# A change to a kernel

A Trainium2 kernel in raw Bass. Each change is traced through the code before it is run; then its result is given, and at the end why.

## The inputs

The reference program's inputs, by name, type and shape:

~~~text
L0_attn_x: float32 [16, 512, 128]
L0_attn_basis: float32 [128, 128]
L0_attn_q_coeffs: float32 [32, 128]
L0_attn_k_coeffs: float32 [32, 128]
L0_attn_v_coeffs: float32 [32, 128]
L0_attn_o_coeffs: float32 [32, 128]
L0_attn_decay_logit: float32 []
L0_attn_out_scale: float32 []
L0_ffn_router_w: float32 [128, 4]
L0_ffn_router_b: float32 [4]
L0_ffn_load_balancer: float32 [4]
L0_ffn_sw_w1: float32 [128, 512]
L0_ffn_sw_w3: float32 [128, 512]
L0_ffn_sw_w2: float32 [512, 128]
L0_ffn_me_eq_w: float32 [128, 128]
L0_ffn_me_eq_b: float32 [128]
L0_ffn_me_wv: float32 [128, 128]
L0_ffn_me_bv: float32 [128]
L0_ffn_me_wo: float32 [128, 128]
L0_ffn_me_bo: float32 [128]
L0_ffn_me_c1w: float32 [128, 256]
L0_ffn_me_c1b: float32 [256]
L0_ffn_me_c2w: float32 [256, 128]
L0_ffn_me_c2b: float32 [128]
L0_ffn_ce_syn_w: float32 [128, 128]
L0_ffn_ce_syn_b: float32 [128]
L0_ffn_ce_wv: float32 [128, 128]
L0_ffn_ce_bv: float32 [128]
L0_ffn_ce_wo: float32 [128, 128]
L0_ffn_ce_bo: float32 [128]
L0_ffn_ce_n1g: float32 [128]
L0_ffn_ce_n1b: float32 [128]
L0_ffn_ce_f1w: float32 [128, 256]
L0_ffn_ce_f1b: float32 [256]
L0_ffn_ce_f2w: float32 [256, 128]
L0_ffn_ce_f2b: float32 [128]
L0_ffn_ce_n2g: float32 [128]
L0_ffn_ce_n2b: float32 [128]
L0_ffn_ce_gen_w: float32 [128, 128]
L0_ffn_ce_gen_b: float32 [128]
L0_ffn_ml_w1: float32 [128, 512]
L0_ffn_ml_b1: float32 [512]
L0_ffn_ml_w2: float32 [512, 128]
L0_ffn_ml_b2: float32 [128]
~~~

## The kernel

This version passes the check below. Parts that the changes do not touch are left out, as marked.

~~~python
from contextlib import ExitStack
import concourse.bass as bass
from concourse import mybir
F32 = mybir.dt.float32
F32R = mybir.dt.float32r
I32 = mybir.dt.int32
ALU = mybir.AluOpType
ACT = mybir.ActivationFunctionType
AX = mybir.AxisListType
P = 128
GROUPS = 16
T = 512
NT = T // P
PAIRS = GROUPS // 2
C = 32
E = 4
I = 512
EPS = 1e-5
DMA_INC = 16
LOADS = [
    [("ce_x0", P + 1), ("ce_wv", P), ("ce_wo", P)],
    [("basisT", P), ("qkT", 4 * C), ("vcT", C), ("ocT", C), ("router", E)],
# ... lines 23 to 27 left out
COL, LOAD_OF, SPAN = {}, {}, []
# ... lines 29 to 36 left out
WCOLS = _at
VECS = ["me_bv", "me_bo", "me_c1b0", "me_c1b1", "ce_bv", "ce_bo", "n1g", "n1b", "f1b0", "f1b1", "f2b",
        "n2g", "n2b", "ml_b10", "ml_b11", "ml_b12", "ml_b13", "ml_b2"]
ROWS = {"gen_b": (0, P), "router_b": (P, E), "balancer": (P + E, E), "decay_logit": (P + 2 * E, 1),
        "out_scale": (P + 2 * E + 1, 1), "me_c2b": (P + 2 * E + 2, P)}
RCOLS = 2 * (P + E + 1)
# ... lines 43 to 46 left out
SCOLS = _at
WEIGHT_SPLITS = [(SPLIT["w1"], "sw_w1", 2 * I), (SPLIT["ml"], "ml_w1", I + 2 * P), (SPLIT["f2"], "f2w", 2 * P + I)]
FIRST_SPLITS = 2
EX_BANK = {3: 0, 0: 1, 2: 1, 1: 0}
LOGW = P + E
TOKW = LOGW + 2 * C
B = 32
BEHIND = NT - 1
SWAPS = P // B
ZEROTH = BEHIND * P - 1
DIAGONALS = ZEROTH + 1 + 2 * P
UNITS = ["tok0", "tok1", "tok2", "tok3", "a0", "b0", "c0", "c1", "c2", "c3", "st", "sc",
         "a1", "b1", "f1_0", "f1_1", "a2", "b2", "a3", "b3", "e3", "f2", "m0", "m1"]
NU = len(UNITS)
BANKS = 4
assert 2 * NU % BANKS == 0
class Group:
    def __init__(self, pair, off):
        self.pair, self.off = pair, off
        self.par = off % 2
    def next(self):
        return Group(self.pair, self.off + 1)
    def prev(self):
        return Group(self.pair, self.off - 1)
    def count(self, per, n):
        return self.pair * (2 * per) + (self.off * per + n)
    def half(self, per, n):
        return self.pair * per + (self.off // 2 * per + n)
    def index(self):
        return self.pair * 2 + self.off
    def bank(self, unit):
        return (NU * self.off + UNITS.index(unit)) % BANKS
    def uses_before(self, unit):
        return self.pair * (2 * NU // BANKS) + (NU * self.off + UNITS.index(unit)) // BANKS
def two_more(g):
    return not (isinstance(g.pair, int) and g.pair == PAIRS - 1)
def wait(eng, sem, value):
    if not isinstance(value, int) or value > 0:
        eng.wait_ge(sem, value)
def build(nc: bass.Bass, x: bass.AP, weights: bass.AP, vecs: bass.AP, rows: bass.AP, out: bass.AP):
    with ExitStack() as ctx:
        def sb(name, shape, dt=F32):
            return ctx.enter_context(nc.sbuf_tensor(name, shape, dt))
        def sem(name):
            return ctx.enter_context(nc.semaphore(name))
        W = sb("W", [P, WCOLS])
        VEC = sb("VEC", [P, len(VECS)])
        ROW = sb("ROW", [P, RCOLS])
        WH = sb("WH", [P, SCOLS], F32R)
        WL = sb("WL", [P, SCOLS], F32R)
        TH = sb("TH", [P, TOKW], F32R)
        TL = sb("TL", [P, TOKW], F32R)
# ... lines 99 to 104 left out
        earlier = sb("earlier", [P, E, E])
# ... lines 106 to 115 left out
        X = [sb(f"X{k}", [P, NT, P]) for k in range(2)]
        OUT = [sb(f"OUT{k}", [P, NT, P]) for k in range(2)]
# ... lines 118 to 128 left out
        Q = sb("Q", [3 * C, T], F32R)
        K = sb("K", [3 * C, T], F32R)
# ... lines 131 to 138 left out
        e3b = sb("e3b", [P, NT, P])
        e3t = sb("e3t", [P, NT, P])
        ub = sb("ub", [P, NT, P])
        ut = sb("ut", [P, NT, P])
        bias1, bias2 = (sb(name, [P, NT, P]) for name in ("bias1", "bias2"))
        h2 = sb("h2", [P, T])
        h2h = sb("h2h", [P, T], F32R)
        h2l = sb("h2l", [P, T], F32R)
# ... lines 147 to 149 left out
        negmean = {k: sb(f"negmean_{k}", [P, NT]) for k in "xc"}
        veps = {k: sb(f"veps_{k}", [P, NT]) for k in "xcu"}
        rstd = {k: sb(f"rstd_{k}", [P, NT]) for k in "xcu"}
        more = sb("more", [P, NT, E, E])
        lean = sb("lean", [P, NT, E])
        tlean = sb("tlean", [P, NT, E])
        half = sb("half", [P, NT, E])
        coef = [sb(f"coef{k}", [P, NT, E]) for k in range(2)]
# ... lines 158 to 162 left out
        gen_s = sb("gen_s", [P, P])
        bcast = sb("bcast", [P, 3, P])
        pr = sb("pr", [P, NT, P])
        gate = sb("gate", [P, 4, T])
        S = [ctx.enter_context(nc.psum_tensor(f"S{b}", [P, T], F32)) for b in range(BANKS)]
        TR = ctx.enter_context(nc.psum_tensor("TR", [P, T], F32))
        EX = [ctx.enter_context(nc.psum_tensor(f"EX{b}", [P, NT, P], F32)) for b in range(2)]
        ATT = ctx.enter_context(nc.psum_tensor("ATT", [P, NT, P], F32))
        LAST1 = [EX[EX_BANK[0]][:, 0, :], EX[EX_BANK[3]][:, 0, :], ATT[:, 0, :], S[0][:, 0:P]]
        qk_bank = ATT[:, :, :].rearrange("p t n -> p (t n)")
        turning = [nc.dram_tensor(f"turning{n}", (P, NT, P), F32, kind="Internal").ap() for n in range(3)]
# ... lines 174 to 201 left out
        e3_kept = sem("e3_kept")
# ... lines 203 to 222 left out
        lean_ready = sem("lean_ready")
        tlean_ready = sem("tlean_ready")
# ... lines 225 to 228 left out
        hid_low = sem("hid_low")
        u_stats = sem("u_stats")
        u_rstd = sem("u_rstd")
        ex_ready = [sem(f"ex_ready{e}") for e in range(E)]
        ex_taken = [sem(f"ex_taken{e}") for e in range(E)]
        biases_added = sem("biases_added")
        route_step = sem("route_step")
        hid3_high = sem("hid3_high")
        hid3_low = sem("hid3_low")
        e3_swapped = sem("e3_swapped")
        u_kept = sem("u_kept")
        u_swapped = sem("u_swapped")
        u_whole = sem("u_whole")
        u_scaled = sem("u_scaled")
        u_turned = sem("u_turned")
        u_read = sem("u_read")
        last_tile = sem("last_tile")
# ... lines 246 to 248 left out
        def w(name, first=0, width=None):
            at, full = COL[name]
            return W[:, at + first:at + first + (full if width is None else width)]
        def vec(name):
            n = VECS.index(name)
            return VEC[:, n:n + 1]
        def row(name):
            at, width = ROWS[name]
            return ROW[:, at:at + width]
        ALL = [S[0], S[1], S[2], S[3], EX[0], EX[1], ATT]
        flat = [b[:, :] if len(b.shape) == 2 else b[:, :, :].rearrange("p t n -> p (t n)") for b in ALL]
        FIRST = ["ce1", "oT", "qkv", "ce", "ce_b"]
        MM = FIRST + ["me1", "gen", "me2", "gen_b", "me", "me_b"]
        TAKEN = [name for name in MM if name not in ("ce1", "oT")]
        SETUP_EX = {"me1": 1, "gen": 0, "me2": 1, "gen_b": 0, "me": 1, "me_b": 1}
        bank_of = [n % len(ALL) if n < len(FIRST) else ALL.index(EX[SETUP_EX[MM[n]]]) for n in range(len(MM))]
        def prod(name, rows_=P, cols=P):
            if name == "me_b":
                return flat[bank_of[MM.index("me")]][:, 2 * P:2 * P + 2]
            return flat[bank_of[MM.index(name)]][0:rows_, 0:cols]
        block = ctx.enter_context(nc.Block())
        def turns(eng, turn, tail):
            turn(Group(0, 0), True, False)
            turn(Group(0, 1), False, False)
            with eng.Fori(1, PAIRS - 1) as i:
                turn(Group(i, 0), False, False)
                turn(Group(i, 1), False, False)
            turn(Group(PAIRS - 1, 0), False, False)
            turn(Group(PAIRS - 1, 1), False, True)
            tail(Group(PAIRS - 1, 1))
        @block.sync
        def _(sp):
            def load_x(g):
                sp.dma_start(X[g.par][:, :, :], x[g.index()].rearrange("(t p) h -> p t h", p=P)) \
                    .then_inc(x_loaded[g.par], DMA_INC)
            load_x(Group(0, 0))
            for n, (a, b) in enumerate(SPAN):
                sp.dma_start(W[:, a:b], weights[:, a:b]).then_inc(w_loaded[n], DMA_INC)
            load_x(Group(0, 1))
            for name in ("gen_b", "me_c2b"):
                at, width = ROWS[name]
                sp.dma_start(row(name), rows[0:1, at:at + width].broadcast_to([P, width])) \
                    .then_inc(bias_rows_loaded, DMA_INC)
            sp.wait_ge(decay_step, DECAY_STEPS)
            diagonals = falling[:, :]
            source, start = diagonals.tensor, diagonals.offset + ZEROTH
# ... lines 295 to 298 left out
            for n in range(BEHIND):
                sp.dma_start(reach[n * C:(n + 1) * C, :], bass.AP(source, start - (P - 1) - n * P,
                                                                  [diagonals.ap[0], [0, C], [1, BEHIND * P]])) \
                    .then_inc(mask_loaded, DMA_INC)
            def swap_back(dst, way, done):
                for j in range(SWAPS):
                    sp.dma_start(dst[j * B:(j + 1) * B, :, :].rearrange("p t (i q) -> p t i q", q=B),
                                 bass.AP(way.tensor, way.offset + j * B, [[T, B], [P, NT], [B * T, P // B], [1, B]])) \
                        .then_inc(done, DMA_INC)
            def swap_x(g):
                sp.wait_ge(x_normed, g.count(NT, NT))
                sp.dma_start(turning[0], xn[:, :, :]).then_inc(x_kept, DMA_INC)
                sp.wait_ge(x_kept, g.prev().count(DMA_INC, DMA_INC))
                swap_back(xb, turning[0], x_swapped)
            def swap_e3_and_u(g):
                b = g.bank("e3")
                sp.wait_ge(released[b], g.uses_before("e3") + 1)
                sp.dma_start(turning[1], e3T[:, :, :]).then_inc(e3_kept, DMA_INC)
                b = g.bank("f2")
                sp.wait_ge(released[b], g.uses_before("f2") + 1)
                sp.dma_start(turning[2], u[:, :].rearrange("p (t n) -> p t n", t=NT)).then_inc(u_kept, DMA_INC)
                sp.wait_ge(u_kept, g.count(DMA_INC, DMA_INC))
                swap_back(ub, turning[2], u_swapped)
                sp.wait_ge(e3_kept, g.count(DMA_INC, DMA_INC))
                swap_back(e3b, turning[1], e3_swapped)
            def store(g):
                sp.wait_ge(ex_taken[3], g.count(1, 1))
                sp.dma_start(out[g.index()].rearrange("(t p) h -> p t h", p=P), OUT[g.par][:, :, :]) \
                    .then_inc(out_stored[g.par], DMA_INC)
            def turn(g, first, last):
                if not first:
                    swap_e3_and_u(g.prev())
                if not last:
                    swap_x(g.next())
                if two_more(g):
                    sp.wait_ge(att_added, g.count(1, 1))
                    load_x(Group(g.pair, g.off + 2))
                if not first:
                    store(g.prev())
            def last_store(g):
                half = NT // 2
                for n in range(2):
                    sp.wait_ge(last_mixed, (n + 1) * half)
                    sp.dma_start(out[g.index()].rearrange("(t p) h -> p t h", p=P)[:, n * half:(n + 1) * half, :],
                                 OUT[g.par][:, n * half:(n + 1) * half, :]).then_inc(out_stored[g.par], DMA_INC)
            turns(sp, turn, last_store)
            for k in range(2):
                sp.wait_ge(out_stored[k], DMA_INC * (PAIRS + k))
        @block.gpsimd
        def _(pool):
            steps = [0]
            def const(ins):
                steps[0] += 1
                ins.then_inc(pool_const, 1)
                pool.wait_ge(pool_const, steps[0])
# ... lines 354 to 364 left out
            def root(k):
                pool.tensor_tensor(veps[k][:, :], mv[k][:, :, 1], eps4[:, :], ALU.add)
                pool.tensor_tensor(negmean[k][:, :], mv[k][:, :, 0], minus1[:, :], ALU.mult)
                pool.drain()
                return pool.tensor_tensor(rstd[k][:, :], veps[k][:, :], nhalf[:, :], ALU.pow)
            def norm(k, src, dst, done):
                root(k)
                pool.drain()
                for t in range(NT):
                    pool.tensor_scalar(dst[:, t, :], src[:, t, 0:P], negmean[k][:, t:t + 1], rstd[k][:, t:t + 1],
                                       ALU.add, ALU.mult).then_inc(done, 1)
            def norm_x(g):
                pool.wait_ge(x_stats, g.count(1, 1))
                norm("x", X[g.par], xn, x_normed)
            pool.wait_ge(x_stats, 1)
            root("x").then_inc(first_root, 1)
            def low_weights(splits):
                for n in splits:
                    first_col, name, width = WEIGHT_SPLITS[n]
                    pool.wait_ge(split_high, n + 1)
                    src = w(name, 0, width)
                    cols = slice(first_col, first_col + width)
                    pool.tensor_tensor(WL[:, cols], src, WH[:, cols], ALU.subtract).then_inc(split_low, 1)
            pool.wait_ge(x_normed, NT)
            low_weights(range(FIRST_SPLITS))
            def turn(g, first, last):
                pool.wait_ge(c_stats, g.count(1, 1))
                norm("c", pl, n1, c_normed)
                if first:
                    low_weights(range(FIRST_SPLITS, len(WEIGHT_SPLITS)))
                    norm_x(g.next())
                if not first:
                    root_u(g.prev())
                for j in range(4):
                    pool.wait_ge(hid3_high, g.count(4, j + 1))
                    pool.tensor_tensor(hid3l[:, j, :], hid[3][:, j, :], hid3h[:, j, :], ALU.subtract) \
                        .then_inc(hid3_low, 1)
                pool.wait_ge(hid_high, g.count(1, 1))
                for j in range(2):
                    pool.tensor_tensor(hidl[:, j, :], hid[2][:, j, :], hidh[:, j, :], ALU.subtract) \
                        .then_inc(hid_low, 1)
                add_biases(g, first)
                if two_more(g):
                    norm_x(Group(g.pair, g.off + 2))
            def add_biases(g, first):
                if first:
                    pool.wait_ge(bias_rows_loaded, 2 * DMA_INC)
                    pool.wait_ge(setup_took, TAKEN.index("gen_b") + 1)
                pool.wait_ge(att_added, g.count(1, 1))
                pool.wait_ge(route_step, g.count(ROUTE_STEPS, ROUTE_STEPS))
                wide = [P, NT, P]
                pool.tensor_tensor(bias1[:, :, :], row("me_c2b").unsqueeze(1).broadcast_to(wide),
                                   coef[g.par][:, :, 1:2].broadcast_to(wide), ALU.mult)
                pool.tensor_tensor(bias2[:, :, :], gen_bias[:, :].unsqueeze(1).broadcast_to(wide),
                                   coef[g.par][:, :, 2:3].broadcast_to(wide), ALU.mult)
                pool.drain()
                pool.tensor_tensor(bias1[:, :, :], bias1[:, :, :], bias2[:, :, :], ALU.add)
                pool.drain()
                ins = pool.tensor_tensor(OUT[g.par][:, :, :], OUT[g.par][:, :, :], bias1[:, :, :], ALU.add)
                ins.then_inc(biases_added, 1)
            def root_u(g):
                pool.wait_ge(u_stats, g.count(1, 1))
                pool.tensor_tensor(veps["u"][:, :], mv["u"][:, :, 1], eps4[:, :], ALU.add)
                pool.drain()
                pool.tensor_tensor(rstd["u"][:, :], veps["u"][:, :], nhalf[:, :], ALU.pow).then_inc(u_rstd, 1)
            turns(pool, turn, root_u)
        @block.scalar
        def _(act):
            small = slice(P, P + 2 * E + 2)
            act.dma_start(ROW[:, small], rows[0:1, small].broadcast_to([P, 2 * E + 2])).then_inc(row_loaded, DMA_INC)
            act.dma_start(VEC[:, :], vecs).then_inc(vec_loaded, DMA_INC)
            act.wait_ge(row_loaded, DMA_INC)
            act.activation(table_pick[:, :], row("decay_logit"), ACT.Gelu)
            act.activation(decay[:, :], row("decay_logit"), ACT.Tanh, scale=0.5).then_inc(decay_tanh, 1)
            def take_x(g):
                act.wait_ge(x_turned, g.count(1, 1))
                act.copy(xh[g.par][:, :], TR[:, :]).then_inc(x_high, 1)
            def high_weights(n):
                first_col, name, width = WEIGHT_SPLITS[n]
                act.wait_ge(w_loaded[LOAD_OF[name]], DMA_INC)
                src = w(name, 0, width)
                act.copy(WH[:, first_col:first_col + width], src).then_inc(split_high, 1)
# ... lines 447 to 476 left out
            def turn(g, first, last):
                def unit(name):
                    act.wait_ge(unit_ready, g.count(NU, UNITS.index(name) + 1))
                    return S[g.bank(name)], released[g.bank(name)]
                def half_gate(j):
                    a, _ = unit(f"a{j}")
                    act.activation(th[:, j, :], a[:, :], ACT.Tanh, scale=0.5).then_inc(th_ready, 1)
# ... lines 484 to 520 left out
                act.wait_ge(released[g.bank("f1_1")], g.uses_before("f1_1") + 1)
                act.copy(hidh[:, :, :], hid[2][:, :, :]).then_inc(hid_high, 1)
                half_gate(2)
                act.wait_ge(lean_ready, g.count(1, 1))
                act.activation(tlean[:, :, :], lean[:, :, :], ACT.Tanh).then_inc(tlean_ready, 1)
                half_gate(3)
                if not last:
                    take_x(g.next())
                wait(act, ex_ready[3], g.count(1, 0))
                e3, free = unit("e3")
                act.activation(e3T[:, :, :].rearrange("p t n -> p (t n)"), e3[:, :], ACT.Identity, bias=vec("ml_b2")).then_inc(free, 1)
                for j in range(2):
                    m, free = unit(f"m{j}")
                    act.activation(hid[1][:, j, :], m[:, :], ACT.Gelu, bias=me_b[:, j:j + 1]).then_inc(free, 1)
            turns(act, turn, lambda g: None)
        @block.vector
        def _(dve):
            chain = [0]
            def link(ins):
                chain[0] += 1
                ins.then_inc(setup_dve, 1)
                dve.wait_ge(setup_dve, chain[0])
            def x_moments(g):
                dve.wait_ge(x_loaded[g.par], g.half(DMA_INC, DMA_INC))
                for t in range(NT):
                    dve.bn_stats(stats["x"][:, t, :], X[g.par][:, t, :])
                dve.drain()
                for t in range(NT):
                    ins = dve.bn_aggr(mv["x"][:, t, :], stats["x"][:, t, :])
                ins.then_inc(x_stats, 1)
            step = [0]
            def decay_link(ins):
                step[0] += 1
                ins.then_inc(decay_step, 1)
                dve.wait_ge(decay_step, step[0])
# ... lines 556 to 570 left out
            def product(name):
                assert TAKEN[taken[0]] == name
                dve.wait_ge(setup_mm, MM.index(name) + 1)
                taken[0] += 1
            def took(ins):
                ins.then_inc(setup_took, 1)
                dve.wait_ge(setup_took, taken[0])
# ... lines 578 to 595 left out
            def x_low(g):
                dve.wait_ge(x_high, g.count(1, 1))
                dve.tensor_tensor(xl[g.par][:, :], TR[:, :], xh[g.par][:, :], ALU.subtract).then_inc(x_split, 1)
# ... lines 599 to 602 left out
            def found_rest(g):
                dve.wait_ge(found_taken, g.count(1, 1))
                dve.tensor_tensor(foundl[:, :], ATT[:, 0, :], foundh[:, :], ALU.subtract).then_inc(found_low, 1)
            def fold_first():
                dve.wait_ge(w_loaded[LOAD_OF["me_x0"]], DMA_INC)
                product("me1")
                dve.tensor_scalar(me_x1[:, P:P + 1], prod("me1", cols=P + 1)[:, P:P + 1], vec("me_bv"), None, ALU.add)
                took(dve.tensor_copy(me_x1[:, 0:P], prod("me1")))
                product("gen")
                took(dve.tensor_copy(gen_c[:, :], prod("gen")))
            def fold_second():
                product("me2")
                dve.tensor_scalar(me_x2[:, P:P + 1], prod("me2", cols=P + 1)[:, P:P + 1], vec("me_bo"), None, ALU.add)
                took(dve.tensor_copy(me_x2[:, 0:P], prod("me2")))
                product("gen_b")
                dve.wait_ge(bias_rows_loaded, 2 * DMA_INC)
                took(dve.tensor_tensor(gen_bias[:, :], prod("gen_b"), row("gen_b"), ALU.add))
            def fold_last():
                me = slice(SPLIT["me"], SPLIT["me"] + 2 * P)
                product("me")
                dve.wait_ge(setup_mm, len(MM))
                link(dve.tensor_copy(WH[:, me], prod("me", cols=2 * P)))
                took(dve.tensor_tensor(WL[:, me], prod("me", cols=2 * P), WH[:, me], ALU.subtract))
                product("me_b")
                took(dve.tensor_tensor(me_b[:, :], prod("me_b", cols=2),
                                       VEC[:, VECS.index("me_c1b0"):VECS.index("me_c1b0") + 2], ALU.add))
            def mix(g, e, added, count=None, src=None):
                dve.wait_ge(ex_ready[e], g.count(1, 1))
                dve.wait_ge(added, g.count(1, 1) if count is None else count)
                for t in range(NT):
                    ins = dve.scalar_tensor_tensor(out=OUT[g.par][:, t, :], in0=(src or EX[EX_BANK[e]])[:, t, :],
                                                   scalar=coef[g.par][:, t, e:e + 1], in1=OUT[g.par][:, t, :],
                                                   op0=ALU.mult, op1=ALU.add)
                ins.then_inc(ex_taken[e], 1)
            def expert2_coefs(g):
                dve.wait_ge(u_rstd, g.count(1, 1))
                dve.tensor_tensor(coef_r[:, :], coef[g.par][:, :, 2], rstd["u"][:, :], ALU.mult).then_inc(u_scaled, 1)
            def expert2(g):
                dve.wait_ge(u_scaled, g.count(1, 1))
                dve.wait_ge(ex_ready[2], g.count(1, 1))
                dve.wait_ge(ex_taken[1], g.count(1, 1))
                for t in range(NT):
                    ins = dve.scalar_tensor_tensor(out=OUT[g.par][:, t, :], in0=EX[EX_BANK[2]][:, t, :],
                                                   scalar=coef_r[:, t:t + 1], in1=OUT[g.par][:, t, :],
                                                   op0=ALU.mult, op1=ALU.add)
                ins.then_inc(ex_taken[2], 1)
            def expert0(g):
                mix(g, 0, biases_added)
            def expert1(g):
                mix(g, 1, ex_taken[0])
            def u_turn(g):
                dve.wait_ge(u_swapped, g.count(SWAPS * DMA_INC, SWAPS * DMA_INC))
                dve.transpose(ut[:, :, :].rearrange("p t n -> p (t n)"), ub[:, :, :].rearrange("p t n -> p (t n)")) \
                    .then_inc(u_whole, 1)
            def u_moments(g):
                dve.wait_ge(u_whole, g.count(1, 1))
                for t in range(NT):
                    dve.bn_stats(stats["u"][:, t, :], ut[:, t, :])
            def last_u_moments():
                dve.wait_ge(u_turned, 1)
                for t in range(NT):
                    ins = dve.bn_stats(stats["u"][:, t, :], ATT[:, t, :])
                ins.then_inc(u_read, 1)
            def u_combine(g):
                dve.drain()
                for t in range(NT):
                    ins = dve.bn_aggr(mv["u"][:, t, :], stats["u"][:, t, :])
                ins.then_inc(u_stats, 1)
            def turn_next(g):
                dve.wait_ge(route_step, g.count(ROUTE_STEPS, ROUTE_STEPS - 1))
                dve.wait_ge(h2_ready, g.count(1, 1))
                dve.wait_ge(x_swapped, g.count(SWAPS * DMA_INC, SWAPS * DMA_INC))
                dve.transpose(TR[:, :], xb[:, :, :].rearrange("p t n -> p (t n)")).then_inc(x_turned, 1)
            def turn(g, first, last):
                def unit(name):
                    dve.wait_ge(unit_ready, g.count(NU, UNITS.index(name) + 1))
                    return S[g.bank(name)], released[g.bank(name)]
                def masked_scores():
                    sc, free = unit("sc")
                    dve.tensor_tensor(pr[:, :, :], sc[:, :].rearrange("p (s t) -> p s t", s=NT),
                                      mask[:, :].unsqueeze(1).broadcast_to([P, NT, P]), ALU.mult).then_inc(free, 1)
                def silu(j):
                    dve.wait_ge(th_ready, g.count(4, j + 1))
                    a, a_free = S[g.bank(f"a{j}")], released[g.bank(f"a{j}")]
                    dve.scalar_tensor_tensor(out=gate[:, j, :], in0=th[:, j, :], scalar=1.0, in1=a[:, :],
                                             op0=ALU.add, op1=ALU.mult).then_inc(a_free, 1)
                    b, b_free = unit(f"b{j}")
                    dve.wait_ge(a_free, g.uses_before(f"a{j}") + 1)
                    dve.tensor_tensor(hid[0][:, j, :], gate[:, j, :], b[:, :], ALU.mult).then_inc(b_free, 1)
                rs = [0]
                def route(ins):
                    rs[0] += 1
                    ins.then_inc(route_step, 1)
                    dve.wait_ge(route_step, g.count(ROUTE_STEPS, rs[0]))
                logit = pl[:, :, P:P + E]
                same = TR[:, 0:NT * E * E].rearrange("p (t e f) -> p t e f", t=NT, e=E)
                again, rank, top = (TR[:, (E + n) * NT * E:(E + n + 1) * NT * E].rearrange("p (t e) -> p t e", t=NT)
                                    for n in range(3))
                topsum = TR[:, (E + 3) * NT * E:(E + 3) * NT * E + NT]
                mine = again.unsqueeze(3).broadcast_to([P, NT, E, E])
                other = logit.unsqueeze(2).broadcast_to([P, NT, E, E])
                for t in range(NT):
                    dve.wait_ge(kv_taken, g.count(NT, t + 1))
# ... lines 706 to 715 left out
                dve.wait_ge(qk_high, g.count(2, 1))
                dve.tensor_tensor(Q[C:2 * C, :], qk_bank[C:2 * C, :], Q[C:2 * C, :], ALU.subtract)
                silu(0)
                if not first:
                    u_turn(g.prev())
                dve.wait_ge(qk_high, g.count(2, 2))
                dve.tensor_tensor(K[2 * C:3 * C, :], qk_bank[3 * C:4 * C, :], K[C:2 * C, :], ALU.subtract) \
                    .then_inc(qk_split, 1)
                if not first:
                    u_moments(g.prev())
                    u_combine(g.prev())
                if first:
                    x_moments(g.next())
                if first:
# ... lines 730 to 741 left out
                silu(1)
                if not first:
                    expert1(g.prev())
                    expert2_coefs(g.prev())
                if first:
                    found_rest(g)
                route(dve.tensor_copy(again, logit))
                route(dve.tensor_tensor(same, other, mine, ALU.is_equal))
                route(dve.tensor_tensor(same, same,
                                        earlier[:, :, :].unsqueeze(1).broadcast_to([P, NT, E, E]), ALU.mult))
                route(dve.tensor_tensor(more[:, :, :, :], other, mine, ALU.is_gt))
                route(dve.tensor_tensor(same, more[:, :, :, :], same, ALU.add))
                if not first:
                    found_rest(g)
                route(dve.tensor_reduce(rank, same, AX.X, ALU.add))
                route(dve.scalar_tensor_tensor(out=top, in0=rank, scalar=1.5, in1=logit,
                                               op0=ALU.is_lt, op1=ALU.mult))
                route(dve.tensor_reduce(topsum, top, AX.X, ALU.add))
                dve.scalar_tensor_tensor(out=lean[:, :, :], in0=topsum.unsqueeze(2).broadcast_to([P, NT, E]),
                                         scalar=-0.5, in1=logit, op0=ALU.mult, op1=ALU.add).then_inc(lean_ready, 1)
                route(dve.tensor_scalar(half[:, :, :], rank, 1.5, 0.5, ALU.is_lt, ALU.mult))
                if not first:
                    expert2(g.prev())
                wait(dve, out_stored[g.par], g.half(DMA_INC, 0))
                dve.wait_ge(att_ready, g.count(1, 1))
                dve.tensor_tensor(OUT[g.par][:, :, :], ATT[:, :, :], X[g.par][:, :, :], ALU.add) \
# ... lines 768 to 771 left out
                silu(3)
                if not first and not last:
                    turn_next(g)
                if not first:
                    wait(dve, ex_taken[3], g.prev().count(1, 0))
                    dve.wait_ge(e3_swapped, g.prev().count(SWAPS * DMA_INC, SWAPS * DMA_INC))
                    dve.transpose(e3t[:, :, :].rearrange("p t n -> p (t n)"), e3b[:, :, :].rearrange("p t n -> p (t n)")) \
                        .then_inc(ex_ready[3], 1)
                if first:
                    turn_next(g)
                if not first:
                    mix(g.prev(), 3, ex_taken[2], src=e3t)
                dve.wait_ge(tlean_ready, g.count(1, 1))
                route(dve.scalar_tensor_tensor(out=coef[g.par][:, :, :], in0=tlean[:, :, :], scalar=1.0,
                                               in1=half[:, :, :], op0=ALU.add, op1=ALU.mult))
                f2, free = unit("f2")
                dve.scalar_tensor_tensor(out=u[:, :], in0=f2[:, :], scalar=vec("f2b"), in1=h2[:, :],
                                         op0=ALU.add, op1=ALU.add).then_inc(free, 1)
                if not last:
                    x_low(g.next())
# ... lines 792 to 796 left out
            def tail(g):
                last_u_moments()
                u_combine(g)
                def zero(t):
                    dve.wait_ge(last_zero, t + 1)
                    dve.scalar_tensor_tensor(out=OUT[g.par][:, t, :], in0=S[t][:, 0:P],
                                             scalar=coef[g.par][:, t, 0:1], in1=OUT[g.par][:, t, :],
                                             op0=ALU.mult, op1=ALU.add).then_inc(last_step, 1)
                dve.wait_ge(ex_taken[3], g.count(1, 1))
                zero(0)
                zero(1)
                dve.wait_ge(u_rstd, g.count(1, 1))
                dve.tensor_tensor(coef_r[:, :], coef[g.par][:, :, 2], rstd["u"][:, :], ALU.mult).then_inc(last_step, 1)
                dve.wait_ge(ex_ready[2], g.count(1, 1))
                dve.wait_ge(last_step, 3)
                for t in range(NT):
                    dve.scalar_tensor_tensor(out=OUT[g.par][:, t, :], in0=TR[:, t * P:(t + 1) * P],
                                             scalar=coef_r[:, t:t + 1], in1=OUT[g.par][:, t, :],
                                             op0=ALU.mult, op1=ALU.add).then_inc(last_step, 1)
                dve.wait_ge(last_step, 6)
                zero(2)
# ... lines 818 to 827 left out
        def _(pe):
            done = [0]
            def setup(name, n_out, lhsT, rhs=None, rows_=P):
                assert MM[done[0]] == name
                before = [n for n in range(done[0]) if bank_of[n] == bank_of[done[0]]]
                if before:
                    after(MM[before[-1]])
                pairs = ((lhsT, rhs),) if rhs is not None else lhsT
                for n, (a, b) in enumerate(pairs):
                    ins = pe.matmul(prod(name, rows_, n_out), a, b, start=(n == 0), stop=(n == len(pairs) - 1))
                ins.then_inc(setup_mm, 1)
                done[0] += 1
            def after(name):
                pe.wait_ge(setup_took, TAKEN.index(name) + 1)
# ... lines 842 to 851 left out
            def idle_products(count, cols):
                for _ in range(count):
                    pe.matmul(ATT[:, 0, :][:, 0:cols], ident[:, :], W[:, 0:cols], start=True, stop=True)
            def turn_x(g):
                for t in range(NT):
                    pe.wait_ge(x_normed, g.count(NT, t + 1))
                    ins = pe.transpose(TR[:, t * P:(t + 1) * P], xn[:, t, :], ident[:, :])
                ins.then_inc(x_turned, 1)
# ... lines 860 to 862 left out
            def fold_first():
                pe.wait_ge(w_loaded[LOAD_OF["me_x0"]], DMA_INC)
                setup("me1", P + 1, w("me_wv"), w("me_x0"))
                pe.wait_ge(setup_act, ACT_SETUP)
                setup("gen", P, center[:, :], gen_s[:, :])
            def fold_second():
                after("me1")
                setup("me2", P + 1, w("me_wo"), me_x1[:, :])
                setup("gen_b", P, bcast[:, 1, :], w("gen_w"))
            def fold_last():
                after("me2")
                setup("me", 2 * P, me_x2[:, 0:P], w("me_c1w"))
                for j in range(2):
                    ins = pe.matmul(prod("me_b")[:, j:j + 1], w("me_c1w", j * P, P),
                                    me_x2[:, P:P + 1], start=True, stop=True)
                ins.then_inc(setup_mm, 1)
            after("ce_b")
            def expert0(g):
                wait(pe, ex_taken[2], g.count(1, 0))
                b = g.bank("b3")
                pe.wait_ge(released[b], g.uses_before("b3") + 1)
                for t in range(NT):
                    for j in range(4):
                        ins = pe.matmul(EX[EX_BANK[0]][:, t, :], hid[0][:, j, t * P:(t + 1) * P],
                                        scaled[:, j * P:(j + 1) * P], start=(j == 0), stop=(j == 3))
                ins.then_inc(ex_ready[0], 1)
            def expert3(g):
                pe.wait_ge(ex_taken[1], g.prev().count(1, 1))
                b = g.bank("e3")
                pe.wait_ge(released[b], g.uses_before("e3") + 1)
                for t in range(NT):
                    ins = pe.transpose(EX[EX_BANK[3]][:, t, :], e3T[:, t, :], ident[:, :])
                ins.then_inc(ex_ready[3], 1)
            def expert1(g):
                wait(pe, ex_taken[1], g.count(1, 0))
                b = g.bank("m1")
                pe.wait_ge(released[b], g.uses_before("m1") + 1)
                for t in range(NT):
                    for j in range(2):
                        ins = pe.matmul(EX[EX_BANK[1]][:, t, :], hid[1][:, j, t * P:(t + 1) * P],
                                        w("me_c2w", j * P, P), start=(j == 0), stop=(j == 1))
                ins.then_inc(ex_ready[1], 1)
            def expert2(g):
                pe.wait_ge(ex_taken[0], g.count(1, 1))
                b = g.bank("f2")
                pe.wait_ge(released[b], g.uses_before("f2") + 1)
                for t in range(NT):
                    ins = pe.matmul(EX[EX_BANK[2]][:, t, :], u[:, t * P:(t + 1) * P], gen_c[:, :],
                                    start=True, stop=True)
                ins.then_inc(ex_ready[2], 1)
            def last_experts(g):
                expert3(g)
                pe.wait_ge(route_step, g.count(ROUTE_STEPS, ROUTE_STEPS - 1))
                for t in range(NT):
                    ins = pe.matmul(TR[:, t * P:(t + 1) * P], u[:, t * P:(t + 1) * P], gen_c[:, :],
                                    start=True, stop=True)
                ins.then_inc(ex_ready[2], 1)
                b = g.bank("b3")
                pe.wait_ge(released[b], g.uses_before("b3") + 1)
                for name in UNITS[-BANKS:]:
                    b = g.bank(name)
                    pe.wait_ge(released[b], g.uses_before(name) + 1)
                for t in range(NT):
                    for j in range(4):
                        ins = pe.matmul(S[t][:, 0:P], hid[0][:, j, t * P:(t + 1) * P],
                                        scaled[:, j * P:(j + 1) * P], start=(j == 0), stop=(j == 3))
                    ins.then_inc(last_zero, 1)
                for t in range(NT):
                    if t == 0:
                        pe.wait_ge(ex_taken[2], g.prev().count(1, 1))
                    elif t == 1:
                        pe.wait_ge(ex_taken[3], g.count(1, 1))
                    elif t == 2:
                        pe.wait_ge(u_read, 1)
                    else:
                        pe.wait_ge(last_step, 1)
                    for j in range(2):
                        ins = pe.matmul(LAST1[t], hid[1][:, j, t * P:(t + 1) * P],
                                        w("me_c2w", j * P, P), start=(j == 0), stop=(j == 1))
                    ins.then_inc(last_tile, 1)
            def turn(g, first, last):
                def fill(name):
                    wait(pe, released[g.bank(name)], g.uses_before(name))
                    return S[g.bank(name)]
                def three(name, col, hi, lo):
                    bank = fill(name)
                    wh, wl = WH[:, col:col + P], WL[:, col:col + P]
                    pe.matmul(bank[:, :], wh, hi, start=True, stop=False)
                    pe.matmul(bank[:, :], wh, lo, start=False, stop=False)
                    pe.matmul(bank[:, :], wl, hi, start=False, stop=True).then_inc(unit_ready, 1)
                h, l = xh[g.par][:, :], xl[g.par][:, :]
                def gates(j):
                    three(f"a{j}", SPLIT["w1"] + j * P, h, l)
                    three(f"b{j}", SPLIT["w3"] + j * P, h, l)
# ... lines 957 to 1064 left out
ROUTE_STEPS = 10
DECAY_STEPS = 10
DECAY_BEFORE_X = 8
IDLE_BEFORE = 5
IDLE_BEHIND = 3
POOL_CONSTS = 11
ACT_SETUP = 4
def kernel(**inputs):
# ... lines 1073 to 1076 left out
    def chunks(m):
        return np.concatenate([m[j * P:(j + 1) * P] for j in range(m.shape[0] // P)], axis=1)
# ... lines 1079 to 1109 left out
    args = [nc.dram_tensor(n, v.shape, mybir.dt.from_np(v.dtype), kind="ExternalInput").ap()
            for n, v in arrays.items()]
    out = nc.dram_tensor("out", (GROUPS, T, P), F32, kind="ExternalOutput").ap()
# ... lines 1113 to 1116 left out
~~~

## The check

Each version is built for the chip and then run in the instruction-level simulator with its race detector on. The run must end, and the outputs must be finite and agree with the reference within bounds. A version can fail by a data race, a semaphore race, a deadlock, NaN or inf, wrong values, a read of memory that it has not written, or a refusal by the build. The simulator fills memory that was never written with NaN and refuses most reads of bytes that still belong to an earlier tile. The race detector takes semaphore waits and drains, with what follows from them, as order. Queue order serves between TensorE's matmuls and transposes, except in the row-tile case below; on another engine it does not order a compute instruction's write after an earlier compute instruction's read, whatever the distance. It also counts as data races, when nothing orders them, two engines on one PSUM bank and 32-partition quadrant, reads included; two matmuls from different row tiles of one tiling mode into one bank and quadrant; and two Pool instructions in which different Q7 cores both read or both write the same 16 partitions, the cores being counted from each operand's start partition. A wait on an engine's compute instruction covers its earlier compute instructions. Most reads of SBUF or PSUM bytes last written under another tensor's name are refused, padding included.

## Change 1, to the kernel above

~~~diff
--- before.py
+++ after.py
@@ -140,7 +140,6 @@
         e3t = sb("e3t", [P, NT, P])
         ub = sb("ub", [P, NT, P])
         ut = sb("ut", [P, NT, P])
-        bias1, bias2 = (sb(name, [P, NT, P]) for name in ("bias1", "bias2"))
         h2 = sb("h2", [P, T])
         h2h = sb("h2h", [P, T], F32R)
         h2l = sb("h2l", [P, T], F32R)
@@ -150,7 +149,9 @@
         negmean = {k: sb(f"negmean_{k}", [P, NT]) for k in "xc"}
         veps = {k: sb(f"veps_{k}", [P, NT]) for k in "xcu"}
         rstd = {k: sb(f"rstd_{k}", [P, NT]) for k in "xcu"}
-        more = sb("more", [P, NT, E, E])
+        same, more = (sb(name, [P, NT, E, E]) for name in ("same", "more"))
+        again, rank, top = (sb(name, [P, NT, E]) for name in ("again", "rank", "top"))
+        topsum = sb("topsum", [P, NT])
         lean = sb("lean", [P, NT, E])
         tlean = sb("tlean", [P, NT, E])
         half = sb("half", [P, NT, E])
@@ -163,6 +164,7 @@
         gen_s = sb("gen_s", [P, P])
         bcast = sb("bcast", [P, 3, P])
         pr = sb("pr", [P, NT, P])
+        bias1, bias2 = (sb(name, [P, NT, P]) for name in ("bias1", "bias2"))
         gate = sb("gate", [P, 4, T])
         S = [ctx.enter_context(nc.psum_tensor(f"S{b}", [P, T], F32)) for b in range(BANKS)]
         TR = ctx.enter_context(nc.psum_tensor("TR", [P, T], F32))
@@ -229,6 +231,7 @@
         hid_low = sem("hid_low")
         u_stats = sem("u_stats")
         u_rstd = sem("u_rstd")
+        u_scaled = sem("u_scaled")
         ex_ready = [sem(f"ex_ready{e}") for e in range(E)]
         ex_taken = [sem(f"ex_taken{e}") for e in range(E)]
         biases_added = sem("biases_added")
@@ -239,7 +242,6 @@
         u_kept = sem("u_kept")
         u_swapped = sem("u_swapped")
         u_whole = sem("u_whole")
-        u_scaled = sem("u_scaled")
         u_turned = sem("u_turned")
         u_read = sem("u_read")
         last_tile = sem("last_tile")
@@ -317,10 +319,10 @@
                 b = g.bank("f2")
                 sp.wait_ge(released[b], g.uses_before("f2") + 1)
                 sp.dma_start(turning[2], u[:, :].rearrange("p (t n) -> p t n", t=NT)).then_inc(u_kept, DMA_INC)
+                sp.wait_ge(e3_kept, g.count(DMA_INC, DMA_INC))
+                swap_back(e3b, turning[1], e3_swapped)
                 sp.wait_ge(u_kept, g.count(DMA_INC, DMA_INC))
                 swap_back(ub, turning[2], u_swapped)
-                sp.wait_ge(e3_kept, g.count(DMA_INC, DMA_INC))
-                swap_back(e3b, turning[1], e3_swapped)
             def store(g):
                 sp.wait_ge(ex_taken[3], g.count(1, 1))
                 sp.dma_start(out[g.index()].rearrange("(t p) h -> p t h", p=P), OUT[g.par][:, :, :]) \
@@ -393,8 +395,6 @@
                 if first:
                     low_weights(range(FIRST_SPLITS, len(WEIGHT_SPLITS)))
                     norm_x(g.next())
-                if not first:
-                    root_u(g.prev())
                 for j in range(4):
                     pool.wait_ge(hid3_high, g.count(4, j + 1))
                     pool.tensor_tensor(hid3l[:, j, :], hid[3][:, j, :], hid3h[:, j, :], ALU.subtract) \
@@ -403,6 +403,8 @@
                 for j in range(2):
                     pool.tensor_tensor(hidl[:, j, :], hid[2][:, j, :], hidh[:, j, :], ALU.subtract) \
                         .then_inc(hid_low, 1)
+                if not first:
+                    root_u(g.prev())
                 add_biases(g, first)
                 if two_more(g):
                     norm_x(Group(g.pair, g.off + 2))
@@ -521,14 +523,14 @@
                 act.wait_ge(released[g.bank("f1_1")], g.uses_before("f1_1") + 1)
                 act.copy(hidh[:, :, :], hid[2][:, :, :]).then_inc(hid_high, 1)
                 half_gate(2)
-                act.wait_ge(lean_ready, g.count(1, 1))
-                act.activation(tlean[:, :, :], lean[:, :, :], ACT.Tanh).then_inc(tlean_ready, 1)
                 half_gate(3)
                 if not last:
                     take_x(g.next())
                 wait(act, ex_ready[3], g.count(1, 0))
                 e3, free = unit("e3")
                 act.activation(e3T[:, :, :].rearrange("p t n -> p (t n)"), e3[:, :], ACT.Identity, bias=vec("ml_b2")).then_inc(free, 1)
+                act.wait_ge(lean_ready, g.count(1, 1))
+                act.activation(tlean[:, :, :], lean[:, :, :], ACT.Tanh).then_inc(tlean_ready, 1)
                 for j in range(2):
                     m, free = unit(f"m{j}")
                     act.activation(hid[1][:, j, :], m[:, :], ACT.Gelu, bias=me_b[:, j:j + 1]).then_inc(free, 1)
@@ -634,10 +636,9 @@
                                                    scalar=coef[g.par][:, t, e:e + 1], in1=OUT[g.par][:, t, :],
                                                    op0=ALU.mult, op1=ALU.add)
                 ins.then_inc(ex_taken[e], 1)
-            def expert2_coefs(g):
+            def expert2(g):
                 dve.wait_ge(u_rstd, g.count(1, 1))
                 dve.tensor_tensor(coef_r[:, :], coef[g.par][:, :, 2], rstd["u"][:, :], ALU.mult).then_inc(u_scaled, 1)
-            def expert2(g):
                 dve.wait_ge(u_scaled, g.count(1, 1))
                 dve.wait_ge(ex_ready[2], g.count(1, 1))
                 dve.wait_ge(ex_taken[1], g.count(1, 1))
@@ -650,11 +651,10 @@
                 mix(g, 0, biases_added)
             def expert1(g):
                 mix(g, 1, ex_taken[0])
-            def u_turn(g):
+            def u_moments(g):
                 dve.wait_ge(u_swapped, g.count(SWAPS * DMA_INC, SWAPS * DMA_INC))
                 dve.transpose(ut[:, :, :].rearrange("p t n -> p (t n)"), ub[:, :, :].rearrange("p t n -> p (t n)")) \
                     .then_inc(u_whole, 1)
-            def u_moments(g):
                 dve.wait_ge(u_whole, g.count(1, 1))
                 for t in range(NT):
                     dve.bn_stats(stats["u"][:, t, :], ut[:, t, :])
@@ -669,7 +669,6 @@
                     ins = dve.bn_aggr(mv["u"][:, t, :], stats["u"][:, t, :])
                 ins.then_inc(u_stats, 1)
             def turn_next(g):
-                dve.wait_ge(route_step, g.count(ROUTE_STEPS, ROUTE_STEPS - 1))
                 dve.wait_ge(h2_ready, g.count(1, 1))
                 dve.wait_ge(x_swapped, g.count(SWAPS * DMA_INC, SWAPS * DMA_INC))
                 dve.transpose(TR[:, :], xb[:, :, :].rearrange("p t n -> p (t n)")).then_inc(x_turned, 1)
@@ -695,11 +694,7 @@
                     ins.then_inc(route_step, 1)
                     dve.wait_ge(route_step, g.count(ROUTE_STEPS, rs[0]))
                 logit = pl[:, :, P:P + E]
-                same = TR[:, 0:NT * E * E].rearrange("p (t e f) -> p t e f", t=NT, e=E)
-                again, rank, top = (TR[:, (E + n) * NT * E:(E + n + 1) * NT * E].rearrange("p (t e) -> p t e", t=NT)
-                                    for n in range(3))
-                topsum = TR[:, (E + 3) * NT * E:(E + 3) * NT * E + NT]
-                mine = again.unsqueeze(3).broadcast_to([P, NT, E, E])
+                mine = again[:, :, :].unsqueeze(3).broadcast_to([P, NT, E, E])
                 other = logit.unsqueeze(2).broadcast_to([P, NT, E, E])
                 for t in range(NT):
                     dve.wait_ge(kv_taken, g.count(NT, t + 1))
@@ -716,14 +711,9 @@
                 dve.wait_ge(qk_high, g.count(2, 1))
                 dve.tensor_tensor(Q[C:2 * C, :], qk_bank[C:2 * C, :], Q[C:2 * C, :], ALU.subtract)
                 silu(0)
-                if not first:
-                    u_turn(g.prev())
                 dve.wait_ge(qk_high, g.count(2, 2))
                 dve.tensor_tensor(K[2 * C:3 * C, :], qk_bank[3 * C:4 * C, :], K[C:2 * C, :], ALU.subtract) \
                     .then_inc(qk_split, 1)
-                if not first:
-                    u_moments(g.prev())
-                    u_combine(g.prev())
                 if first:
                     x_moments(g.next())
                 if first:
@@ -742,26 +732,12 @@
                 silu(1)
                 if not first:
                     expert1(g.prev())
-                    expert2_coefs(g.prev())
                 if first:
                     found_rest(g)
-                route(dve.tensor_copy(again, logit))
-                route(dve.tensor_tensor(same, other, mine, ALU.is_equal))
-                route(dve.tensor_tensor(same, same,
-                                        earlier[:, :, :].unsqueeze(1).broadcast_to([P, NT, E, E]), ALU.mult))
-                route(dve.tensor_tensor(more[:, :, :, :], other, mine, ALU.is_gt))
-                route(dve.tensor_tensor(same, more[:, :, :, :], same, ALU.add))
                 if not first:
                     found_rest(g)
-                route(dve.tensor_reduce(rank, same, AX.X, ALU.add))
-                route(dve.scalar_tensor_tensor(out=top, in0=rank, scalar=1.5, in1=logit,
-                                               op0=ALU.is_lt, op1=ALU.mult))
-                route(dve.tensor_reduce(topsum, top, AX.X, ALU.add))
-                dve.scalar_tensor_tensor(out=lean[:, :, :], in0=topsum.unsqueeze(2).broadcast_to([P, NT, E]),
-                                         scalar=-0.5, in1=logit, op0=ALU.mult, op1=ALU.add).then_inc(lean_ready, 1)
-                route(dve.tensor_scalar(half[:, :, :], rank, 1.5, 0.5, ALU.is_lt, ALU.mult))
-                if not first:
-                    expert2(g.prev())
+                    u_moments(g.prev())
+                    u_combine(g.prev())
                 wait(dve, out_stored[g.par], g.half(DMA_INC, 0))
                 dve.wait_ge(att_ready, g.count(1, 1))
                 dve.tensor_tensor(OUT[g.par][:, :, :], ATT[:, :, :], X[g.par][:, :, :], ALU.add) \
@@ -772,18 +748,33 @@
                 silu(3)
                 if not first and not last:
                     turn_next(g)
+                route(dve.tensor_copy(again[:, :, :], logit))
+                route(dve.tensor_tensor(same[:, :, :, :], other, mine, ALU.is_equal))
+                route(dve.tensor_tensor(same[:, :, :, :], same[:, :, :, :],
+                                        earlier[:, :, :].unsqueeze(1).broadcast_to([P, NT, E, E]), ALU.mult))
+                route(dve.tensor_tensor(more[:, :, :, :], other, mine, ALU.is_gt))
+                route(dve.tensor_tensor(same[:, :, :, :], more[:, :, :, :], same[:, :, :, :], ALU.add))
+                route(dve.tensor_reduce(rank[:, :, :], same[:, :, :, :], AX.X, ALU.add))
+                route(dve.scalar_tensor_tensor(out=top[:, :, :], in0=rank[:, :, :], scalar=1.5, in1=logit,
+                                               op0=ALU.is_lt, op1=ALU.mult))
+                route(dve.tensor_reduce(topsum[:, :], top[:, :, :], AX.X, ALU.add))
+                dve.scalar_tensor_tensor(out=lean[:, :, :], in0=topsum[:, :].unsqueeze(2).broadcast_to([P, NT, E]),
+                                         scalar=-0.5, in1=logit, op0=ALU.mult, op1=ALU.add).then_inc(lean_ready, 1)
+                route(dve.tensor_scalar(half[:, :, :], rank[:, :, :], 1.5, 0.5, ALU.is_lt, ALU.mult))
+                if first:
+                    turn_next(g)
+                if not first:
+                    expert2(g.prev())
+                dve.wait_ge(tlean_ready, g.count(1, 1))
+                route(dve.scalar_tensor_tensor(out=coef[g.par][:, :, :], in0=tlean[:, :, :], scalar=1.0,
+                                               in1=half[:, :, :], op0=ALU.add, op1=ALU.mult))
                 if not first:
                     wait(dve, ex_taken[3], g.prev().count(1, 0))
                     dve.wait_ge(e3_swapped, g.prev().count(SWAPS * DMA_INC, SWAPS * DMA_INC))
                     dve.transpose(e3t[:, :, :].rearrange("p t n -> p (t n)"), e3b[:, :, :].rearrange("p t n -> p (t n)")) \
                         .then_inc(ex_ready[3], 1)
-                if first:
-                    turn_next(g)
                 if not first:
                     mix(g.prev(), 3, ex_taken[2], src=e3t)
-                dve.wait_ge(tlean_ready, g.count(1, 1))
-                route(dve.scalar_tensor_tensor(out=coef[g.par][:, :, :], in0=tlean[:, :, :], scalar=1.0,
-                                               in1=half[:, :, :], op0=ALU.add, op1=ALU.mult))
                 f2, free = unit("f2")
                 dve.scalar_tensor_tensor(out=u[:, :], in0=f2[:, :], scalar=vec("f2b"), in1=h2[:, :],
                                          op0=ALU.add, op1=ALU.add).then_inc(free, 1)
@@ -912,7 +903,6 @@
                 ins.then_inc(ex_ready[2], 1)
             def last_experts(g):
                 expert3(g)
-                pe.wait_ge(route_step, g.count(ROUTE_STEPS, ROUTE_STEPS - 1))
                 for t in range(NT):
                     ins = pe.matmul(TR[:, t * P:(t + 1) * P], u[:, t * P:(t + 1) * P], gen_c[:, :],
                                     start=True, stop=True)
~~~

### Trace

1. The diff, in order.
 - SBUF: `bias1`, `bias2` move down the allocation list. New SBUF tensors `same`, `again`, `rank`, `top`, `topsum` replace views of the PSUM bank `TR`.
 - Semaphore `u_scaled` is declared earlier in the list; no use of it is lost.
 - SP: in `swap_e3_and_u` the e3 swap goes before the u swap (`e3_kept`, `u_kept`, `e3b`, `ub`).
 - Pool: `root_u(g.prev())` moves behind the hid3l and hidl subtractions.
 - ACT: the `lean_ready` wait and the `tlean` activation move from between `half_gate(2)` and `half_gate(3)` to behind the `e3T` activation.
 - DVE helpers: `expert2_coefs` folds into `expert2`, `u_turn` into `u_moments`; `turn_next` loses its `route_step` wait.
 - DVE turn: `u_moments`/`u_combine` move behind `found_rest`; the routing moves behind `silu(3)`; `expert2(g.prev())` and the `coef` step now stand before the `e3t` transpose and `mix 3`.
 - PE: `last_experts` loses its `route_step` wait before writing `TR`.

2. Allocation and operands. The growth per partition is `same` 4·4·4·4 = 256 B, `again`, `rank`, `top` 64 B each, `topsum` 16 B: 464 B in all, before any padding. The bias tensors only change place. Each new tensor is written by a DVE instruction before it is read: `again` by the `tensor_copy` from `logit`, `same` by `is_equal`, `rank` and `topsum` by reductions, `top` by the `is_lt` instruction. All are F32, and DVE takes SBUF operands. `route` waits on `route_step` after each, so the same-engine read-after-write, which the Trainium skill says the pipeline drain does not make safe, is ordered.

3. `route_step` count: again, same, same, more, same, rank, top, topsum, half make nine, and `coef` makes ten, equal to `ROUTE_STEPS = 10`. `lean` increments `lean_ready` instead. The Pool wait in `add_biases` for 10 per group still means that `coef` is written.

4. SP order. The e3 pair, then the u pair, each behind its own kept semaphore: for group 0 `e3_kept >= 16`, `u_kept >= 16`. Does the swap overwrite `ub` while DVE still reads it? The swap for g needs `released` of f2 for g, incremented by DVE at `scalar_tensor_tensor(out=u...)`, late in turn g, behind the `ub` transpose of g.prev in the same turn, whose completion `u_whole` DVE has waited for. Closed.

5. Pool. `root_u(g.prev())` now waits behind `hid3_high` and `hid_high` of g. In ACT the `hidh` copy with `hid_high` stands before `half_gate(2)`, and before anything moved. DVE needs `u_rstd` of g.prev first in `expert2(g.prev())`, after `silu(3)`. As far as printed, ACT needs only the units and `released[f1_1]` to reach `hid_high`. The lines producing `hid3_high` are partly left out. Nothing printed makes this move wait backwards.

6. `turn_next` and `TR`. The dropped `route_step` wait kept the transpose off the routing views in `TR`. Those views are gone, so what else reads `TR`? Ahead of the transpose, as far as printed, ACT's `xh` copy and DVE's `x_low`, both of the previous x. `x_low(g)` waits `x_high` for g, so it follows ACT's copy; the `h2_ready` wait and the DVE semaphore waits in a turn come later. For the PE's `TR` write in `last_experts`, `expert3` waits `ex_taken[1]` for group 14, incremented by DVE in turn 15, behind `x_low` for group 15 at the end of turn 14. A wait on an engine's compute instruction covers its earlier compute instructions, so this closes.

7. The ACT move, group 0 (pair 0, off 0). ACT runs `half_gate(2)`, `half_gate(3)`, `take_x(group 1)` waiting `x_turned >= 2`. Then `wait(act, ex_ready[3], g.count(1, 0))` has value 0·2 + 0·1 + 0 = 0, which the helper `wait` skips. Then unit e3, `e3T`, then `lean_ready >= 1`, `tlean_ready` goes to 1.
 DVE in turn 0: routing, `lean_ready` = 1, `half`, then `turn_next(g)` in the first branch, which supplies the x turn for group 1, then `tlean_ready >= 1`. So `take_x` is fed before DVE waits for `tlean`. No cycle here.

8. Group 1 (pair 0, off 1), `first` false, `last` false. Does anything DVE has yet to do feed ACT before `tlean`?
 ACT, in program order: `half_gate(3)`; `take_x(group 2)`, fed by the `turn_next(g)` that DVE runs straight after `silu(3)`; then `wait(act, ex_ready[3], g.count(1, 0))` with value 0·2 + 1·1 + 0 = 1, so ACT waits `ex_ready[3] >= 1`; then e3 and `e3T`; only then `lean_ready >= 2` and the activation that raises `tlean_ready` to 2.
 DVE, in program order: routing; `expert2(group 0)`; `dve.wait_ge(tlean_ready, g.count(1, 1))`, which is `>= 2`; the `coef` step; only then the `e3t` transpose with `.then_inc(ex_ready[3], 1)` for group 0.

9. Who increments `ex_ready[3]` for group 0? Printed increments are the DVE `e3t` transpose, under `if not first`, so first in turn 1, and PE `expert3`, called in print from `last_experts` for group 15. In turn 0 DVE never reaches a transpose to `e3t`. So `ex_ready[3]` is 0 when DVE stands at `tlean_ready >= 2`.
 Who increments `tlean_ready`? Only the ACT activation, once per turn, so it is 1 until ACT passes `ex_ready[3] >= 1`.
 ACT waits for DVE's transpose, DVE waits for ACT's `tanh`, and each stands behind the other's wait in its own stream. This is a cycle.

10. Could left-out lines open it? PE's turn is partly left out. If it raised `ex_ready[3]` for every group, then with the DVE increment there would be two per group, and the waits `g.count(1, 0)` and `g.count(1, 1)` count one per group. In the old order `tlean` in ACT came before the `ex_ready[3]` wait, and in DVE the `e3t` transpose came before the `tlean_ready` wait; both sides were reversed by the diff.

11. Remaining places. `expert2(g.prev())` still waits `u_rstd`, `u_scaled`, `ex_ready[2]` and `ex_taken[1]` before using `coef_r`. `mix 3` waits `ex_ready[3]` and `ex_taken[2]`, as printed. `coef[g.par]` is written while group g.prev uses the other parity, so writing it before `mix 3` clobbers nothing. The store for g.prev and the PE work behind `ex_taken[3]` stall as consequences of the cycle.

12. Weighing. The buffer moves, the swap order, the Pool move and the `TR` freeing show no unordered access. The cycle of steps 8 and 9 is met in turn 1 on every schedule, since it depends on program order in two streams and not on timing. The run is expected to stop in the second group, with ACT on `ex_ready[3]` and DVE on `tlean_ready`.

Verdict before the run: it deadlocks (chance of passing: 3 in 100).

### Result

The version deadlocked.

~~~text
DeadlockException: Deadlock detected!
simulate(): machine quiescent with 8 timeline(s) still parked — deadlock:
  Core 0: DVE waits for ACT, ACT waits for PE, PE waits for DVE.
  The program has branches, so an instruction said to be still to come may never run.
  Core 0: DVE is stuck at I-1402 (TensorScalarPtr, kernel.py:769): tlean_ready (Sem160) is 1 and must be >= 2. ACT I-738 (Activation, kernel.py:533) would add 1, but comes 2 instructions after I-735, where ACT is stuck; 4 more instructions would add to it.
  Core 0: ACT is stuck at I-735 (EventSemaphore, just before kernel.py:531): ex_ready3 (Sem172) is 0 and must be >= 1. PE I-3321 (Matmult, kernel.py:885) would add 1, but comes 576 instructions after I-2540, where PE is stuck; 5 more instructions would add to it.
  Core 0: PE is stuck at I-2540 (RegisterAlu, just before kernel.py:950): x_split (Sem140) is 2 and must be >= 3. DVE I-1415 (TensorTensor, kernel.py:600) would add 1, but comes 9 instructions after I-1402, where DVE is stuck; 3 more instructions would add to it.
  Core 0: SP is stuck at I-101 (DMACopy, kernel.py:328): ex_taken3 (Sem176) is 0 and must be >= 1. DVE I-1411 (TensorScalarPtr, kernel.py:635) would add 1, but comes 7 instructions after I-1402, where DVE is stuck; 5 more instructions would add to it.
  Core 0: PL is stuck at I-362 (TensorTensor, kernel.py:418): route_step (Sem178) is 19 and must be >= 20. DVE I-1402 (TensorScalarPtr, kernel.py:769) would add 1, but DVE is stuck at it; 40 more instructions wo
~~~

## Trying a fix

Steps 8 and 9 found it: DVE at `tlean_ready` 1 of 2, ACT at `ex_ready3` 0 of 1, each ahead of the other's increment. PE I-3321 is not the missing one; the `e3t` transpose is. Tanh needs only `lean`, so it goes before ACT's `ex_ready[3]` wait.

~~~diff
--- before.py
+++ after.py
@@ -527,9 +527,9 @@
                 if not last:
                     take_x(g.next())
+                act.wait_ge(lean_ready, g.count(1, 1))
+                act.activation(tlean[:, :, :], lean[:, :, :], ACT.Tanh).then_inc(tlean_ready, 1)
                 wait(act, ex_ready[3], g.count(1, 0))
                 e3, free = unit("e3")
                 act.activation(e3T[:, :, :].rearrange("p t n -> p (t n)"), e3[:, :], ACT.Identity, bias=vec("ml_b2")).then_inc(free, 1)
-                act.wait_ge(lean_ready, g.count(1, 1))
-                act.activation(tlean[:, :, :], lean[:, :, :], ACT.Tanh).then_inc(tlean_ready, 1)
                 for j in range(2):
                     m, free = unit(f"m{j}")
~~~

ACT now waits for `lean_ready` behind `half_gate(3)` and `take_x`; DVE reaches `lean` with `silu(3)` fed and without needing `e3T`. It then gets `tlean_ready`, writes `coef` and transposes `e3t`, which frees ACT. No semaphore count or buffer size changes. The remaining risk is a fault hidden behind the stop: the moved `expert2` against left-out PE lines, or the dropped `route_step` waits in the last group. Both look covered by other waits. Chance of passing: 86 in 100.

The patched version passed the check.

The run confirms the cause and the ACT reorder; the patched version was not run on a chip. It cures the fault and adds no wait, but gives up the place of the tanh behind `e3T`. The DVE's `e3t` transpose could instead go ahead of its `tlean_ready` wait, untried. The forecast's "dropped `route_step` waits in the last group" is wrong: one stood in `last_experts`, the other in `turn_next`, which the last turn does not call. That DVE reaches `lean` without `e3T` rests in part on left-out lines of the turns; the first run's message bears it out for the second group, where `route_step` stood at 19 while ACT was parked ahead of `e3T`.

## Why change 1 failed

A wait whose first due increment stands behind a wait on another engine, which in turn needs an increment from behind the first wait, can never be met. The rule comes from the two program orders in the code. Before the change, `tlean` stood ahead of ACT's `ex_ready[3]` wait, and the transpose ahead of DVE's `tlean_ready` wait. The Trainium skill's page on debugging hangs lists unsatisfiable waits as a cause, so a chip would hang (not run).

The trace in hindsight. Steps 8 and 9 decided it, and both hold. Step 11 spoke of PE work behind `ex_taken[3]`; the message adds that PE itself was parked on `x_split`, 2 of 3. Steps 5 and 10 leaned on left-out lines: step 5 for the makers of `hid3_high` and for its claim that ACT needs "only the units and `released[f1_1]`", which cannot be checked beyond the printed lines because lines 484 to 520 of ACT's turn are left out, and step 10 for other increments of `ex_ready[3]`. The result settles step 10, since the semaphore stood at 0. The patched version keeps the buffer, swap and Pool moves and passed, so the doubts in steps 4 to 6 close under the simulator only.

To carry over. When a change moves a wait or an increment, on one engine or several, list for each wait that it touches the instruction that raises it to its value. Then follow the waits ahead of that instruction, through every engine they lead to, and check that none of them needs an increment from behind the first wait.
